# Moving the iota constants used by the one-hot compares into spare columns of PSUM banks 4, 5 and 6

A Trainium2 kernel in raw Bass, reviewed for correctness before it was run.

## The reference

~~~python
import numpy as np
import jax
import jax.numpy as jnp
def _softmax(x, axis=-1):
    return jax.nn.softmax(x, axis=axis)
def _gelu(x):
    return jax.nn.gelu(x, approximate=True)
def _silu(x):
    return jax.nn.silu(x)
def _sigmoid(x):
    return jax.nn.sigmoid(x)
def _layernorm(x, axis=-1, eps=1e-05):
    m = jnp.mean(x, axis=axis, keepdims=True)
    v = jnp.var(x, axis=axis, keepdims=True)
    return (x - m) / jnp.sqrt(v + eps)
def _scatter_add(tgt, idx, src, axis=0):
    return tgt.at[idx].add(src)
def _segment_sum(src, seg, n):
    return jax.ops.segment_sum(src, seg, n)
kernel_name = 'mk_gnn_preln_d2_gnn_r32_a7ceda'
def setup_inputs(seed: int=0):
    np.random.seed(seed)
    _w = jnp.asarray
    def _rec_inputs():
        import jax
        import jax.numpy as jnp
        _gk = jax.random.key(seed)
        x = -0.0002117 + 1 * jax.random.normal(jax.random.fold_in(_gk, 1), (3125, 256), jnp.float32)
        _s = jax.random.randint(jax.random.fold_in(_gk, 2), (25000,), 0, 3125, jnp.int32)
        _d = jax.random.randint(jax.random.fold_in(_gk, 3), (25000,), 0, 3125, jnp.int32)
        _loop = jnp.arange(3125, dtype=jnp.int32)
        src = jnp.concatenate([_s, _d, _loop])
        dst = jnp.concatenate([_d, _s, _loop])
        _o = jnp.argsort(dst, stable=True)
        src = src[_o]
        dst = dst[_o]
        edge_weight = jax.random.uniform(jax.random.fold_in(_gk, 12), (53125,), jnp.float32, 0.0, 1)
        return (x, src, dst, edge_weight)
    x, src, dst, edge_weight = _rec_inputs()
    def _L0_gnn_setup():
        import jax, jax.numpy as jnp
        import numpy as np
        N_NODES = 3125
        N_EDGES = 100000
        C = 256
        key = jax.random.key(seed)
        k1, k2, k3, k4 = jax.random.split(key, 4)
        x = jax.random.normal(k1, (N_NODES, C), dtype=jnp.float32)
        edge_weight = jax.random.uniform(k2, (N_EDGES,), dtype=jnp.float32)
        row = jax.random.randint(k3, (N_EDGES,), 0, N_NODES)
        col = jax.random.randint(k4, (N_EDGES,), 0, N_NODES)
        edge_index = jnp.stack([row, col]).astype(jnp.int64)
        return {'x': x, 'edge_weight': edge_weight, 'edge_index': edge_index}
    _L0_gnn_all = _L0_gnn_setup()
    _L0_gnn_in = {k: v for k, v in _L0_gnn_all.items() if k in ()}
    del _L0_gnn_all
    def _L1_gnn_setup():
        import jax, jax.numpy as jnp
        import numpy as np
        ALPHA = 0.2
        LN_EPS = 1e-05
        def _gat_layer(x, src, dst, W, b, a, g, beta, N, concat):
            h = x @ W.T + b
            d = W.shape[0]
            s_src = h @ a[:d]
            s_dst = h @ a[d:]
            score = s_src[src] + s_dst[dst]
            e = jnp.exp(-jax.nn.leaky_relu(score, ALPHA))
            h_prime = jax.ops.segment_sum(e[:, None] * h[dst], src, num_segments=N)
            mu = jnp.mean(h_prime, axis=-1, keepdims=True)
            var = jnp.var(h_prime, axis=-1, keepdims=True)
            h_prime = (h_prime - mu) * jax.lax.rsqrt(var + LN_EPS) * g + beta
            return jax.nn.elu(h_prime) if concat else h_prime
        key = jax.random.key(seed)
        ks = jax.random.split(key, 13)
        N, E, F, D, H = (50000, 25000, 256, 64, 8)
        S = 0.02
        inp = {'embeds': jax.random.normal(ks[0], (N, F), dtype=jnp.float32), 'W_heads': jax.random.normal(ks[1], (H, D, F), dtype=jnp.float32) * S, 'b_heads': jax.random.normal(ks[2], (H, D), dtype=jnp.float32) * S, 'a_heads': jax.random.normal(ks[3], (H, 2 * D), dtype=jnp.float32) * S, 'g_heads': jnp.ones((H, D), dtype=jnp.float32), 'beta_heads': jnp.zeros((H, D), dtype=jnp.float32), 'W_out': jax.random.normal(ks[4], (F, D * H), dtype=jnp.float32) * S, 'b_out': jax.random.normal(ks[5], (F,), dtype=jnp.float32) * S, 'a_out': jax.random.normal(ks[6], (2 * F,), dtype=jnp.float32) * S, 'g_out': jnp.ones((F,), dtype=jnp.float32), 'beta_out': jnp.zeros((F,), dtype=jnp.float32), 'edge_index': jax.random.randint(ks[7], (2, E), 0, N, dtype=jnp.int32)}
        return inp
    _L1_gnn_all = _L1_gnn_setup()
    _L1_gnn_in = {k: v for k, v in _L1_gnn_all.items() if k in ('W_heads', 'b_heads', 'a_heads', 'g_heads', 'beta_heads', 'W_out', 'b_out', 'a_out', 'g_out', 'beta_out')}
    del _L1_gnn_all
    return {'x': x, 'src': src, 'dst': dst, 'edge_weight': edge_weight, 'L1_gnn_W_heads': _L1_gnn_in['W_heads'], 'L1_gnn_b_heads': _L1_gnn_in['b_heads'], 'L1_gnn_a_heads': _L1_gnn_in['a_heads'], 'L1_gnn_g_heads': _L1_gnn_in['g_heads'], 'L1_gnn_beta_heads': _L1_gnn_in['beta_heads'], 'L1_gnn_W_out': _L1_gnn_in['W_out'], 'L1_gnn_b_out': _L1_gnn_in['b_out'], 'L1_gnn_a_out': _L1_gnn_in['a_out'], 'L1_gnn_g_out': _L1_gnn_in['g_out'], 'L1_gnn_beta_out': _L1_gnn_in['beta_out']}
def reference(x, src, dst, edge_weight, L1_gnn_W_heads, L1_gnn_b_heads, L1_gnn_a_heads, L1_gnn_g_heads, L1_gnn_beta_heads, L1_gnn_W_out, L1_gnn_b_out, L1_gnn_a_out, L1_gnn_g_out, L1_gnn_beta_out):
    import jax
    import jax.numpy as jnp
    def _L0_gnn_ref(x, edge_weight, edge_index):
        import jax, jax.numpy as jnp
        import numpy as np
        N_NODES = 3125
        N_EDGES = 100000
        C = 256
        n = x.shape[0]
        c_half = x.shape[-1] // 2
        row, col = (edge_index[0], edge_index[1])
        ones = jnp.ones(edge_index.shape[1], dtype=x.dtype)
        deg_row = jax.ops.segment_sum(ones, row, num_segments=n)
        deg_col = jax.ops.segment_sum(ones, col, num_segments=n)
        w = edge_weight[:, None]
        msg_fwd = w * x[col, :c_half]
        x_fwd = jax.ops.segment_sum(msg_fwd, row, num_segments=n)
        x_fwd = x_fwd / jnp.clip(deg_row, 1.0)[:, None]
        msg_bwd = w * x[row, c_half:]
        x_bwd = jax.ops.segment_sum(msg_bwd, col, num_segments=n)
        x_bwd = x_bwd / jnp.clip(deg_col, 1.0)[:, None]
        return jnp.concatenate([x_fwd, x_bwd], axis=-1)
    def _L1_gnn_ref(embeds, W_heads, b_heads, a_heads, g_heads, beta_heads, W_out, b_out, a_out, g_out, beta_out, edge_index):
        import jax, jax.numpy as jnp
        import numpy as np
        ALPHA = 0.2
        LN_EPS = 1e-05
        def _gat_layer(x, src, dst, W, b, a, g, beta, N, concat):
            h = x @ W.T + b
            d = W.shape[0]
            s_src = h @ a[:d]
            s_dst = h @ a[d:]
            score = s_src[src] + s_dst[dst]
            e = jnp.exp(-jax.nn.leaky_relu(score, ALPHA))
            h_prime = jax.ops.segment_sum(e[:, None] * h[dst], src, num_segments=N)
            mu = jnp.mean(h_prime, axis=-1, keepdims=True)
            var = jnp.var(h_prime, axis=-1, keepdims=True)
            h_prime = (h_prime - mu) * jax.lax.rsqrt(var + LN_EPS) * g + beta
            return jax.nn.elu(h_prime) if concat else h_prime
        N = embeds.shape[0]
        src, dst = (edge_index[0], edge_index[1])
        H = W_heads.shape[0]
        heads = [_gat_layer(embeds, src, dst, W_heads[i], b_heads[i], a_heads[i], g_heads[i], beta_heads[i], N, concat=True) for i in range(H)]
        x = jnp.concatenate(heads, axis=1)
        out = _gat_layer(x, src, dst, W_out, b_out, a_out, g_out, beta_out, N, concat=False)
        return jax.nn.elu(out)
    edge_index = jnp.stack([src, dst])
    h = jnp.maximum(_layernorm(x, axis=-1), 0.0)
    x = x + _L0_gnn_ref(h, edge_weight, edge_index)
    h = jnp.maximum(_layernorm(x, axis=-1), 0.0)
    x = x + _L1_gnn_ref(h, L1_gnn_W_heads, L1_gnn_b_heads, L1_gnn_a_heads, L1_gnn_g_heads, L1_gnn_beta_heads, L1_gnn_W_out, L1_gnn_b_out, L1_gnn_a_out, L1_gnn_g_out, L1_gnn_beta_out, edge_index)
    return x
_drawn_inputs = setup_inputs
def setup_inputs(seed=0):
    import zlib
    import numpy as np
    out = dict(_drawn_inputs(seed))
    spreads = {'L1_gnn_g_heads': (1.0, 0.2),
     'L1_gnn_beta_heads': (0.0, 0.1),
     'L1_gnn_g_out': (1.0, 0.2),
     'L1_gnn_beta_out': (0.0, 0.1)}
    factors = {'L1_gnn_a_heads': 8.0, 'L1_gnn_a_out': 22.837}
    for name, (base, spread) in spreads.items():
        noise = np.random.default_rng([zlib.crc32(name.encode()), seed]).standard_normal(out[name].shape)
        drawn = base * np.exp(spread * noise) if base else spread * noise
        out[name] = jnp.asarray(drawn.astype(out[name].dtype))
    for name, factor in factors.items():
        out[name] = (out[name] * factor).astype(out[name].dtype)
    return out
~~~

## The kernel before

This version passed the check below.

Parts that the change does not touch are left out, as marked.

~~~python
import concourse.bass as bass
from concourse import mybir
from contextlib import ExitStack
F32 = mybir.dt.float32
I32 = mybir.dt.int32
BF16 = mybir.dt.bfloat16
FP16 = mybir.dt.float16
U16 = mybir.dt.uint16
ALU = mybir.AluOpType
ACT = mybir.ActivationFunctionType
AX = mybir.AxisListType
P = 128
N = 3125
C = 256
HALF = C // 2
E = 53125
HEADS, D = 8, 64
HD = HEADS * D
T = -(-N // P)
LAST = N - (T - 1) * P
COLS = 420
FULL = E // COLS
TAIL = E - FULL * COLS
GP = 2
GROUPS = (E + T * (GP * P - 1)) // (GP * P)
CHUNKS = GROUPS * GP
QUAD = 4
QUADS = CHUNKS // QUAD
UNROLL = 4
SLOTS = UNROLL * QUAD
TILE_AT = 4
ROUNDS = CHUNKS // SLOTS
W1 = HD + HEADS
W2 = C + 1
BATCH = 10
BATCHES = COLS // BATCH
CUT = (0, 14 * SLOTS, CHUNKS)
WIDEST = max(CUT[1], CHUNKS - CUT[1])
SPREAD = 52
RING = 2
FIELDS = 6 * P
SLOT_W = BATCH * (FIELDS + WIDEST) // 2
BLOCK = 5
HEAD_BLOCKS = [range(t, min(T, t + 4)) for t in range(0, T, 4)]
EPS = 1e-5
ALPHA = 0.2
GROUP = GP * P
def tiles_done(groups):
    return sum(1 for t in range(T) if (E + (t + 1) * (GROUP - 1)) // GROUP <= groups)
FIRST = next(q for q in range(QUADS) if tiles_done(2 * q + 2))
BLOCKS = [range(tiles_done(2 * q), tiles_done(2 * q + 2)) for q in range(FIRST, QUADS)]
SUMS0 = 6
assert tiles_done(GROUPS) == T and all(1 <= len(b) <= 2 for b in BLOCKS) and len(BLOCKS) < 16
assert CHUNKS % SLOTS == 0 and CHUNKS <= 512 and P * COLS >= E and FULL < P and COLS % BATCH == 0
assert SLOT_W <= 12 * HD and T % BLOCK == 0 and all(c % 2 == 0 for c in CUT)
def build(nc, x, src, dst, edge_weight, W_heads, b_heads, a_heads, g_heads, beta_heads,
          W_out, b_out, a_out, g_out, beta_out, out):
    ctx = ExitStack()
    with ctx:
        def sb(name, shape, dt=F32):
            return ctx.enter_context(nc.sbuf_tensor(name, shape, dt))
        def sem(name):
            return ctx.enter_context(nc.semaphore(name))
        ctx.enter_context(nc.allow_non_contiguous_dma(reason="small weight vectors"))
        bank = [ctx.enter_context(nc.psum_tensor(f"bank{i}", [P, 512], F32)) for i in range(8)]
        turned = [bank[i][:, 0:QUAD * P // 2].bitcast(BF16) for i in range(2)]
        table_a = nc.dram_tensor("table_a", (T * P, HALF), F32, kind="Internal").ap()
        table_b = nc.dram_tensor("table_b", (T * P, HALF), F32, kind="Internal").ap()
        table_1 = nc.dram_tensor("table_1", (T * P, W1), F32, kind="Internal").ap()
        table_2 = nc.dram_tensor("table_2", (T * P, W2), F32, kind="Internal").ap()
        iota_f = sb("iota_f", [P, 512])
        iota_lane = sb("iota_lane", [P, P], BF16)
        iota_chunk = sb("iota_chunk", [P, CHUNKS], FP16)
        row_i = sb("row_i", [P, 1], I32)
        row_f = sb("row_f", [P, 1])
        ident = sb("ident", [P, P])
        ident_bf = sb("ident_bf", [P, P], BF16)
        before = sb("before", [P, P])
        ones = sb("ones", [P, COLS])
        eps = sb("eps", [P, 1])
        scratch = sb("scratch", [P, 12 * HD])
        def carve(at, a, b):
            return scratch[:, at:at + a * b].rearrange("p (a b) -> p a b", a=a)
        in_tile = scratch[:, 0:T * COLS // 2].bitcast(BF16).rearrange("p (t c) -> p t c", t=T)
        msg = carve(0, 2 * QUAD, HD)
        square = carve(0, 8, HD)
        neg_exp = carve(4 * HD, 2, HD)
        final = carve(6 * HD, 4, C)
        prep = scratch[:, T * COLS // 2:T * COLS // 2 + 2 * COLS].bitcast(I32)
        ohT = scratch[:, 8 * HD:9 * HD].bitcast(BF16).rearrange("p (a b) -> p a b", a=2)
        featT = carve(10 * HD, 2, HD)
        off_by = carve(10 * HD, 2 * QUAD, P)
        scratch2 = sb("scratch2", [P, 7 * COLS])
        def row_of(n, width=COLS):
            return scratch2[:, n * COLS:n * COLS + width]
        lo_i, tile_f, pos, pos_i = row_of(0).bitcast(I32), row_of(1), row_of(2), row_of(3).bitcast(I32)
        rank = row_of(4, 2 * COLS).rearrange("p (a c) -> p a c", a=2)
        mask_now = row_of(6).bitcast(BF16).rearrange("p (a c) -> p a c", a=2)
        s_odd, s_node = row_of(4, WIDEST), row_of(5, WIDEST)
        iota_i = row_of(2, 512).bitcast(I32)
        stage = row_of(0, 2 * W1).rearrange("p (a c) -> p a c", a=2)
        at = 2 * W1
        head_mean = scratch2[:, at:at + T * HEADS].rearrange("p (t h) -> p t h", h=HEADS)
        head_var = scratch2[:, at + T * HEADS:at + 2 * T * HEADS].rearrange("p (t h) -> p t h", h=HEADS)
        xs = sb("xs", [P, T, C])
        work = sb("work", [P, T, HD])
        stats = sb("stats", [P, T, 6])
        mv = sb("mv", [P, T, 2])
        rstd = sb("rstd", [P, T])
        nbias = sb("nbias", [P, T])
        norm = work[:, :, 0:C]
        acc = {"S": work[:, :, C:C + HALF + 1], "D": work[:, :, 0:HALF + 1]}
        s_src1 = sb("s_src1", [P, T, HEADS])
        s_src2 = sb("s_src2", [P, T, 1])
        s_rest = [scratch[:, 9 * HD + i * T * HEADS:9 * HD + (i + 1) * T * HEADS].rearrange("p (t h) -> p t h", h=HEADS) for i in range(2)]
        given = sb("given", [P, 15, COLS])
        nat = {"src": given[:, 0, :].bitcast(I32), "dst": given[:, 1, :].bitcast(I32)}
        nat_w = given[:, 2, :]
        def pairs(row, dt):
            return given[:, row, :].bitcast(dt).rearrange("p (c two) -> p c two", two=2)
        bits = [prep[:, 0:COLS], prep[:, COLS:2 * COLS], given[:, 14, :].bitcast(I32)]
        w_part = [pairs(3 + f, BF16) for f in range(3)]
        lane = {"S": pairs(6, BF16), "D": pairs(10, BF16)}
        chunk = {"S": pairs(7, FP16), "D": pairs(11, FP16)}
        half_index = {"S": pairs(8, FP16), "D": pairs(12, FP16)}
        odd_and_lo = {"S": given[:, 9, :], "D": given[:, 13, :]}
        count = sb("count", [P, T])
        cap_i = sb("cap_i", [P, T], I32)
        cap = sb("cap", [P, T])
        cap_sum = sb("cap_sum", [P, T])
        first = sb("first", [P, T])
        pad_at = sb("pad_at", [P, 1])
        group_no = sb("group_no", [P, 2])
        tile_of = sb("tile_of", [P, 2])
        group_tile = {o: sb(f"group_tile_{o}", [1, TILE_AT + GROUPS], I32) for o in "SD"}
        sort_ring = sb("sort_ring", [P, BATCH * FIELDS // 2])
        def ring_field(slot, f, dt=BF16):
            a = (scratch if slot == 0 else sort_ring)[:, f * BATCH * P // 2:(f + 1) * BATCH * P // 2]
            return a.bitcast(dt).rearrange("p (j c) -> p j c", c=P)
        oh_lane = [ring_field(r, 0) for r in range(RING)]
        oh_w = [[ring_field(r, 1 + f) for f in range(3)] for r in range(RING)]
        oh_i2 = [ring_field(r, 4) for r in range(RING)]
        oh_i1 = [ring_field(r, 5, FP16) for r in range(RING)]
        s_lo = {o: sb(f"s_lo_{o}", [P, CHUNKS]) for o in "SD"}
        s_idx = {o: sb(f"s_idx_{o}", [P, CHUNKS], I32) for o in "SD"}
        s_w = {o: sb(f"s_w_{o}", [P, CHUNKS]) for o in "SD"}
        rdeg = sb("rdeg", [P, T, 1])
        rows_near = sb("rows_near", [P, SLOTS // 2, W1])
        rows_far = given[:, :, :].rearrange("p a c -> p (a c)")[:, 0:SLOTS // 2 * W1].rearrange("p (a c) -> p a c", c=W1)
        rows0 = rows_near[:, :, :].rearrange("p a c -> p (a c)")[:, 0:SLOTS * (HALF + 1)].rearrange("p (a c) -> p a c", c=HALF + 1)
        chunk_rows = rows_near[:, :, :].rearrange("p a c -> p (a c)")[:, SLOTS * (HALF + 1):SLOTS * (HALF + 1) + BATCH * WIDEST // 2]
        oh_chunk = [a.bitcast(BF16).rearrange("p (j c) -> p j c", c=WIDEST) for a in (scratch[:, BATCH * FIELDS // 2:SLOT_W], chunk_rows)]
        def sum0(g):
            return bank[4 + g // 2 % 3][:, g % 2 * (HALF + 1):(g % 2 + 1) * (HALF + 1)]
        def scores1(t):
            return bank[7 if t % 2 else 1][:, 0:2 * HEADS]
        def row_slots(a, n):
            return (rows_near if a < SLOTS // 2 else rows_far)[:, a % (SLOTS // 2):a % (SLOTS // 2) + n, :]
# ... lines 159 to 272 left out
        def _(sp):
# ... lines 274 to 291 left out
            for table, half in ((table_a, 0), (table_b, 1)):
                sp.dma_start(table.rearrange("(t p) c -> p t c", p=P),
                             work[:, :, half * HALF:(half + 1) * HALF]).then_inc(tab_ab, 16)
            sp.wait_ge(edges_sorted, 4)
            sp.dma_start(bias["1"], b_heads.rearrange("h d -> (h d)").partition_broadcast(P)).then_inc(q_gains, 16)
# ... lines 297 to 312 left out
        def _(pool):
            nc.gpsimd.iota(iota_i[:, :], pattern=[[1, 512]], base=0, channel_multiplier=0).then_inc(iota_made, 1)
            nc.gpsimd.iota(row_i[:, :], pattern=[[0, 1]], base=0, channel_multiplier=1).then_inc(iota_made, 1)
            nc.gpsimd.memset(xs[:, T - 1, :], 0.0).then_inc(pad_row, 1)
# ... lines 317 to 322 left out
            def gather_layer0(phase, order, table):
                for c in range(CHUNKS):
                    if c in CUT:
                        pool.wait_ge(edges_sorted, phase * 2 + CUT.index(c) + 1)
                    pool.wait_ge(chunks_summed, phase * CHUNKS + c + 1)
                    gather(table, rows0[:, c % SLOTS, 0:HALF], order, c)
            def gather_layer1(o, table, width):
                for c in range(CHUNKS):
                    if c >= SLOTS and o == "1":
                        pool.wait_ge(msg_ready[o], c + 1 - SLOTS)
                    elif c >= SLOTS:
                        pool.wait_ge(sum_ready[o], (c - SLOTS) // GP + 1)
                    gather(table, row_slots(c % SLOTS, 1)[:, 0, 0:width], "S", c)
            linked = [0]
# ... lines 337 to 341 left out
            def both(a):
                return a.unsqueeze(2).to_broadcast([P, COLS, 2])
            def weight_parts():
                a, b = given[:, 10, :], given[:, 11, :]
# ... lines 346 to 374 left out
            for n in range(len(HEAD_BLOCKS) + 3):
                if 2 <= n < len(HEAD_BLOCKS) + 2:
                    pool.wait_ge(head_scales, n - 1)
                    for t in HEAD_BLOCKS[n - 2]:
                        y = work[:, t, :].rearrange("p (h d) -> p h d", h=HEADS)
                        nc.gpsimd.tensor_tensor(y, y, head_var[:, t, :].unsqueeze(2).to_broadcast([P, HEADS, D]), ALU.mult).then_inc(head_normed, 1)
                if n < len(HEAD_BLOCKS):
                    pool.wait_ge(head_sum, n + 1)
                    for t in HEAD_BLOCKS[n]:
                        y = work[:, t, :].rearrange("p (h d) -> p h d", h=HEADS)
                        nc.gpsimd.tensor_tensor(y, y, head_mean[:, t, :].unsqueeze(2).to_broadcast([P, HEADS, D]), ALU.subtract).then_inc(centred, 1)
                if n >= 3:
                    for t in HEAD_BLOCKS[n - 3]:
# ... lines 388 to 395 left out
        def _(act):
# ... lines 397 to 404 left out
            def scale_rows(o, phase, q):
                for k in range(QUAD):
                    c, slot = q * QUAD + k, (q * QUAD + k) % SLOTS
                    act.wait_ge(gathered[slot], 16 * (phase * ROUNDS + c // SLOTS + 1))
                    nc.scalar.activation(rows0[:, slot, 0:HALF], rows0[:, slot, 0:HALF], ACT.Copy,
                                         scale=s_w[o][:, c:c + 1]).then_inc(rows_scaled, 1)
            def normalise(t):
# ... lines 412 to 459 left out
            def attend(o):
                heads = HEADS if o == "1" else 1
                def one_hots(q, u):
# ... lines 463 to 465 left out
                    for k in range(QUAD):
                        last = nc.scalar.activation(off_by[:, side + k, :], iota_f[:, 0:P], ACT.Abs, scale=-1.0,
                                                    bias=s_lo["S"][:, bass.ds(q * QUAD + k, 1)])
                    last.then_inc(off_made[o], 1)
# ... lines 470 to 549 left out
        def _(pe):
# ... lines 551 to 577 left out
            for k in range(4):
                nc.tensor.matmul(bank[5][:, 0:16], bh_col[:, k:k + 1].to_broadcast([P, P]), ah[:, k * 16:(k + 1) * 16],
                                 start=(k == 0), stop=(k == 3))
            for k in range(2):
                last = nc.tensor.matmul(bank[5][:, 16:18], bo_col[:, k:k + 1].to_broadcast([P, P]), ao[:, k:k + 3:2],
                                        start=(k == 0), stop=(k == 1))
            last.then_inc(pe_chain, 1)
# ... lines 585 to 598 left out
            def sum_rows(o, phase, q):
                pe.wait_ge(oh_ready[o], q + 1)
                for k in range(QUAD):
                    c = q * QUAD + k
                    g, slot = c // GP, c % SLOTS
                    if k == 0:
                        pe.wait_ge(sum_free[o], g + QUAD // GP)
                    pe.wait_ge(rows_scaled, phase * CHUNKS + c + 1)
                    nc.tensor.matmul(sum0(g), oh[:, slot, :], rows0[:, slot, :],
                                     start=(k % GP == 0), stop=(k % GP == GP - 1)).then_inc(chunks_summed, 1)
            pe.wait_ge(w_evac, 1)
            for b in range(BATCHES):
# ... lines 611 to 669 left out
                    last.then_inc(dense_psum["2"], 1)
            def dense_2():
                for n in range(len(HEAD_BLOCKS) + 2):
                    if n < len(HEAD_BLOCKS):
                        head_transposes(n)
                    if n >= 2:
                        head_dense(n - 2)
            def attend(o):
                heads, width = (HEADS, HD) if o == "1" else (1, C)
                def transposed(q, u):
                    pe.wait_ge(oh_ready[o], q + 1)
                    for k in range(QUAD):
                        upper = oh[:, u % UNROLL * QUAD + k, :].bitcast(BF16)[:, 1:2 * P:2]
                        last = nc.tensor.transpose(turned[u % 2][:, k * P:(k + 1) * P], upper, ident_bf[:, :])
                    last.then_inc(ohT_psum[o], 1)
                def source_scores(q, u, tiles):
                    pe.wait_ge(ohT_ready[o], q + 1)
                    if q == 0:
                        pe.wait_ge(s_split, int(o))
                    for k in range(QUAD):
                        for f in range(3):
                            last = nc.tensor.matmul(bank[2 + u % 2][:, k * heads:(k + 1) * heads], ohT[:, u % 2, k * P:(k + 1) * P],
                                                    s_parts[:, f, bass.ds(tiles[k // 2], 1), 0:heads].rearrange("p t h -> p (t h)"),
                                                    start=(f == 0), stop=(f == 2))
                    last.then_inc(ssrc_ready[o], 1)
                def sums(q, u):
                    for k in range(QUAD):
                        if k % GP == 0:
                            pe.wait_ge(sum_free[o], q * 2 + (k // GP + 1))
                        pe.wait_ge(msg_ready[o], q * QUAD + (k + 1))
                        m = msg[:, u % 2 * QUAD + k, 0:width]
                        if o == "1":
                            lanes, rows = oh[:, u * QUAD + k, :], m
                        else:
                            lanes, rows = m[:, 0:P], row_slots(u * QUAD + k, 1)[:, 0, 0:width]
                        mm = nc.tensor.matmul(bank[4 + u % 2 * 2 + k // GP][:, 0:width], lanes, rows,
                                              start=(k % GP == 0), stop=(k % GP == GP - 1))
                        if k % GP == GP - 1:
                            mm.then_inc(sum_ready[o], 1)
                def turn(i):
                    n = 2 * UNROLL if not isinstance(i, int) or i < ROUNDS - 1 else 2 * UNROLL - 2
                    tiles = tile_numbers(mybir.EngineType.PE, "S", i * (2 * UNROLL) + (TILE_AT + 2), n)
                    for u in range(UNROLL):
                        q = i * UNROLL + u
                        if not isinstance(i, int) or q + 1 < QUADS:
                            source_scores(i * UNROLL + (u + 1), u + 1, tiles[2 * u:2 * u + 2])
                        if not isinstance(i, int) or q + 2 < QUADS:
                            transposed(i * UNROLL + (u + 2), u + 2)
                        sums(q, u)
                transposed(0, 0)
                transposed(1, 1)
                source_scores(0, 0, tile_numbers(mybir.EngineType.PE, "S", TILE_AT, 2))
                turn(0)
                for i in range(1, ROUNDS - 1):
                    turn(i)
                turn(ROUNDS - 1)
            pe.wait_ge(dense_dve["1"], T)
            attend("1")
            dense_2()
            pe.wait_ge(dense_dve["2"], T)
            attend("2")
        @block.vector
        def _(dve):
            v = nc.vector
            linked = [0]
            def link(ins):
                linked[0] += 1
                ins.then_inc(dve_chain, 1)
                dve.wait_ge(dve_chain, linked[0])
            v.memset(nat["src"][:, :], T * P).then_inc(q_pad, 1)
            v.memset(nat["dst"][:, :], T * P).then_inc(q_pad, 1)
            v.memset(nat_w[:, :], 0.0).then_inc(q_pad, 1)
            v.memset(ah[:, :], 0.0).then_inc(q_pad, 1)
            v.memset(ones[:, :], 1.0)
            v.memset(eps[:, :], EPS)
            v.memset(rows0[:, :, HALF:HALF + 1], 1.0)
            for o in "SD":
                v.memset(group_tile[o][0:1, 0:TILE_AT], 0)
            dve.wait_ge(iota_made, 2)
            link(v.tensor_copy(iota_f[:, :], iota_i[:, :]))
            link(v.tensor_copy(row_f[:, :], row_i[:, :]))
            link(v.tensor_scalar(pad_at[:, :], row_f[:, :], float(-FULL), 0.0, ALU.add, ALU.max))
            link(v.tensor_scalar(pad_at[:, :], pad_at[:, :], float(COLS), float(P * CHUNKS + 1), ALU.mult, ALU.add))
            v.tensor_copy(group_no[:, 0:1], row_f[:, :])
            v.tensor_scalar(group_no[:, 1:2], row_f[:, :], float(P), None, ALU.add)
            v.tensor_copy(iota_lane[:, :], iota_i[:, 0:P])
            v.tensor_copy(iota_chunk[:, :], iota_i[:, 0:CHUNKS])
            v.tensor_scalar(ident[:, :], iota_f[:, 0:P], row_f[:, :], None, ALU.is_equal)
            v.tensor_scalar(ident_bf[:, :], iota_f[:, 0:P], row_f[:, :], None, ALU.is_equal)
            link(v.tensor_scalar(before[:, :], iota_f[:, 0:P], row_f[:, :], None, ALU.is_gt))
            dve.sem_inc(consts_made, 1)
            dve.sem_inc(chunks_summed, SLOTS)
            dve.sem_inc(col_free, RING)
            for o in "SD":
                dve.sem_inc(sum_free[o], SUMS0)
            def tile_statistics(t):
                v.bn_stats(stats[:, bass.ds(t, 1), :].rearrange("p t c -> p (t c)"),
                           xs[:, bass.ds(t, 1), :].rearrange("p t c -> p (t c)")).then_inc(stats_ready, 1)
            def tile_moments(t, before):
                dve.wait_ge(stats_ready, t + (before + 1))
                v.bn_aggr(mv[:, t, :], stats[:, t, :]).then_inc(moments_ready, 1)
            def scales(n, a, b):
                dve.wait_ge(std_ready, n + 1)
                link(v.reciprocal(rstd[:, a:b], rstd[:, a:b]))
                v.scalar_tensor_tensor(out=nbias[:, a:b], in0=mv[:, a:b, 0], scalar=-1.0, in1=rstd[:, a:b],
                                       op0=ALU.mult, op1=ALU.mult).then_inc(nb_ready, 1)
            def at_t(a, t):
                return a[:, bass.ds(t, 1), :].rearrange("p t c -> p (t c)")
            def split_key(key):
                link(v.tensor_scalar(lo_i[:, :], key, 7, None, ALU.logical_shift_right))
                link(v.tensor_copy(tile_f[:, :], lo_i[:, :]))
            def index_bits(key, other):
                v.tensor_scalar(bits[0], other, 1, None, ALU.logical_shift_right)
                v.tensor_scalar(bits[1], other, 1, 7, ALU.bitwise_and, ALU.logical_shift_left)
                v.tensor_scalar(bits[2], key, P - 1, None, ALU.bitwise_and).then_inc(bits_made, 1)
            def count_tile(t, mask):
                v.tensor_scalar(mask, tile_f[:, :], float(t), 0.0, ALU.is_equal, ALU.add,
                                accum_out=count[:, t:t + 1]).then_inc(counted, 1)
            def rank_tile(t, mask, before, between=None):
                side = t % 2
                v.tensor_tensor_scan(rank[:, side, :], ones[:, :], mask, first[:, t:t + 1], ALU.mult, ALU.add).then_inc(ranked, 1)
                if between:
                    between()
                dve.wait_ge(ranked, before + t + 1)
                return v.copy_predicated(pos[:, :], mask.bitcast(U16), rank[:, side, :])
            def mask_tile(t):
                v.tensor_scalar(mask_now[:, t % 2, :], tile_f[:, :], float(t), None, ALU.is_equal).then_inc(masked, 1)
            def rank_tile_again(t, before):
                dve.wait_ge(masked, t + 1)
                return rank_tile(t, mask_now[:, t % 2, :], before, (lambda: mask_tile(t + 1)) if t + 1 < T else None)
            def first_positions(n):
                dve.wait_ge(offsets, n + 1)
                link(v.tensor_scalar(cap[:, :], bank[7][:, 0:T], float(GP * P - 1), None, ALU.add))
                link(v.tensor_copy(cap_i[:, :], cap[:, :]))
                link(v.tensor_scalar(cap_i[:, :], cap_i[:, :], 8, None, ALU.logical_shift_right))
                link(v.tensor_copy(cap[:, :], cap_i[:, :]))
                link(v.tensor_tensor_scan(cap_sum[:, :], ones[:, 0:T], cap[:, :], 0.0, ALU.mult, ALU.add))
                link(v.tensor_sub(first[:, :], cap_sum[:, :], cap[:, :]))
                link(v.scalar_tensor_tensor(out=first[:, :], in0=first[:, :], scalar=float(GP * P), in1=bank[6][:, 0:T],
                                            op0=ALU.mult, op1=ALU.add))
                for j in range(2):
                    last = v.tensor_scalar(pos[:, 0:T], cap_sum[:, :], group_no[:, j:j + 1], 0.0, ALU.is_le, ALU.add,
                                           accum_out=tile_of[:, j:j + 1])
                    link(last)
                v.tensor_scalar(tile_of[:, :], tile_of[:, :], float(T - 1), None, ALU.min).then_inc(tiles_found, 1)
                link(v.tensor_scalar(pos[:, :], iota_f[:, 0:COLS], pad_at[:, :], None, ALU.add))
            def chunks_and_lanes(o, n, last):
                if last is not None:
                    link(last)
                link(v.tensor_scalar(pos[:, :], pos[:, :], -1.0, None, ALU.add))
                link(v.tensor_copy(pos_i[:, :], pos[:, :]))
                link(v.tensor_scalar(lo_i[:, :], pos_i[:, :], P - 1, None, ALU.bitwise_and))
                link(v.tensor_copy(lane[o], lo_i[:, :].unsqueeze(2).to_broadcast([P, COLS, 2])))
                link(v.tensor_scalar(lo_i[:, :], pos_i[:, :], 7, None, ALU.logical_shift_right))
                link(v.tensor_copy(chunk[o], lo_i[:, :].unsqueeze(2).to_broadcast([P, COLS, 2])))
                dve.wait_ge(tiles_in_row, n + 1)
                v.tensor_copy(group_tile[o][0:1, TILE_AT:], bank[7][0:1, 2 * P:2 * P + GROUPS])
            def place_batch(part, o, h, b):
                n, width = part * BATCHES + b, CUT[h + 1] - CUT[h]
                slot, cols = n % RING, slice(b * BATCH, (b + 1) * BATCH)
                def two(a):
                    return a.rearrange("p j (c two) -> p j c two", two=2)
                def along(a, w):
                    return a[:, cols, :].unsqueeze(2).to_broadcast([P, BATCH, w // 2, 2])
                def across(a, w):
                    return a.rearrange("p (c two) -> p c two", two=2).unsqueeze(1).to_broadcast([P, BATCH, w // 2, 2])
                dve.wait_ge(col_free, n + 1)
                v.tensor_tensor(two(oh_lane[slot]), across(iota_lane[:, :], P), along(lane[o], P), ALU.is_equal).then_inc(lane_ready, 1)
                v.tensor_tensor(two(oh_chunk[slot][:, :, 0:width]), across(iota_chunk[:, CUT[h]:CUT[h + 1]], width),
                                along(chunk[o], width), ALU.is_equal)
                dve.wait_ge(lane_ready, n + 1)
                for f in range(3):
                    v.tensor_tensor(two(oh_w[slot][f]), two(oh_lane[slot]), along(w_part[f], P), ALU.mult)
                v.tensor_tensor(two(oh_i1[slot]), two(oh_lane[slot]), along(half_index[o], P), ALU.mult).then_inc(col_ready, 1)
            def merge(part, o, h):
                at, to = CUT[h], CUT[h + 1]
                odd, node = s_odd[:, 0:to - at], s_node[:, 0:to - at]
                dve.wait_ge(col_free, RING + (part + 1) * BATCHES)
                link(v.tensor_scalar(node, bank[2][:, at:to], -1.0, None, ALU.add))
                link(v.tensor_scalar(odd, node, float(P), None, ALU.is_ge))
                v.scalar_tensor_tensor(out=s_idx[o][:, at:to], in0=bank[1][:, at:to], scalar=2.0, in1=odd, op0=ALU.mult, op1=ALU.add)
                v.tensor_copy(s_w[o][:, at:to], bank[0][:, at:to])
                link(v.scalar_tensor_tensor(out=s_lo[o][:, at:to], in0=odd, scalar=-float(P), in1=node, op0=ALU.mult, op1=ALU.add))
                dve.sem_inc(edges_sorted, 1)
            def one_hots(o, phase, q):
                dve.wait_ge(chunks_summed, phase * CHUNKS + q * QUAD + QUAD)
                v.tensor_tensor(oh[:, q * QUAD % SLOTS:q * QUAD % SLOTS + QUAD, :],
                                iota_f[:, 0:P].unsqueeze(1).to_broadcast([P, QUAD, P]),
                                s_lo[o][:, q * QUAD:(q + 1) * QUAD].unsqueeze(2).to_broadcast([P, QUAD, P]),
                                ALU.is_equal).then_inc(oh_ready[o], 1)
            def add_group(o, acc, tile, g, psum, banks):
                dve.wait_ge(sum_free[o], g + banks)
                a = acc[:, bass.ds(tile, 1), :].rearrange("p t c -> p (t c)")
                v.tensor_add(a, a, psum).then_inc(sum_free[o], 1)
            def add_sums(o, phase, q, tiles):
                dve.wait_ge(chunks_summed, SLOTS + phase * CHUNKS + QUAD * (q + 1))
                for j in range(2):
                    g = q * 2 + j
                    add_group(o, acc[o], tiles[j], g, sum0(g), SUMS0)
            def layer0(o, phase, between):
                one_hots(o, phase, 0)
                for q in range(QUADS + 2):
                    if q % 4 == 0:
                        tiles = tile_numbers(mybir.EngineType.DVE, o, TILE_AT + 2 * q - 4, min(8, GROUPS + 4 - 2 * q))
                    if q + 1 < QUADS:
                        one_hots(o, phase, q + 1)
                    if q >= 2:
                        add_sums(o, phase, q - 2, tiles[q % 4 * 2:q % 4 * 2 + 2])
                    part, po, h, b = part_beside(phase, q)
                    if b is not None:
                        place_batch(part, po, h, b)
                        if b == BATCHES - 1:
                            merge(part, po, h)
                    between(q)
            def degrees(o, a, b):
                link(v.tensor_scalar(rdeg[:, a:b, :], acc[o][:, a:b, HALF:HALF + 1], 1.0, None, ALU.max))
                link(v.reciprocal(rdeg[:, a:b, :], rdeg[:, a:b, :]))
            def add_means(o, half, a, b):
                mean = acc[o][:, a:b, 0:HALF]
                link(v.tensor_tensor(mean, mean, rdeg[:, a:b, :].to_broadcast([P, b - a, HALF]), ALU.mult))
                link(v.tensor_tensor(half[:, a:b, :], half[:, a:b, :], mean, ALU.add))
            dve.wait_ge(q_edges["src"], 32)
            split_key(nat["src"])
            for t in range(T):
                count_tile(t, in_tile[:, t, :])
            dve.wait_ge(q_edges["dst"], 32)
            index_bits(nat["src"], nat["dst"])
            first_positions(0)
            for t in range(T):
                last = rank_tile(t, in_tile[:, t, :], 0)
            chunks_and_lanes("S", 0, last)
            split_key(nat["dst"])
            dve.wait_ge(q_x, 32)
            dve.wait_ge(fields_made, 1)
            for b in range(BATCHES):
                for t in range(2 * b, min(T, 2 * b + 2)):
                    tile_statistics(t)
                    count_tile(t, mask_now[:, t % 2, :])
                for t in range(max(0, 2 * b - 2), min(T, 2 * b)):
                    tile_moments(t, 0)
                if b == 14:
                    index_bits(nat["dst"], nat["src"])
                if b == 15:
                    scales(0, 0, T)
                if b == 16:
                    first_positions(1)
                    mask_tile(0)
                if 17 <= b < 17 + T:
                    last = rank_tile_again(b - 17, T)
                if b == 16 + T:
                    link(last)
                place_batch(0, "S", 0, b)
            merge(0, "S", 0)
            chunks_and_lanes("D", 1, None)
            dve.wait_ge(acc_zeroed, 1)
            dve.wait_ge(pe_chain, 1)
            dve.wait_ge(fields_made, 2)
            layer0("S", 0, lambda q: None)
            dve.wait_ge(acc_zeroed, 2)
            def dense(o, width, ns, s_src, landed, t):
                dve.wait_ge(dense_psum[o], t + 1)
                if t >= 2:
                    dve.wait_ge(landed[t % 2], 16 * (t // 2))
                psum = bank[2 + t % 2] if o == "1" else bank[4 + t % 4]
                v.tensor_tensor(stage[:, t % 2, 0:width], psum[:, 0:width], bias[o], ALU.add)
                s = scores1(t) if o == "1" else psum[:, width:width + 2]
                b_s = bah if o == "1" else bao
                v.tensor_tensor(s_src[:, t, :], s[:, 0:ns], b_s[:, 0:ns], ALU.add)
                v.tensor_tensor(stage[:, t % 2, width:width + ns], s[:, ns:2 * ns], b_s[:, ns:2 * ns], ALU.add).then_inc(dense_dve[o], 1)
            def block_rows(n):
                a, b = BLOCKS[n].start, BLOCKS[n].stop
                dve.wait_ge(sum_free["D"], SUMS0 + 2 * (FIRST + n + 1))
                degrees("D", a, b)
                add_means("D", xs[:, :, HALF:C], a, b)
                for t in BLOCKS[n]:
                    tile_statistics(t)
                for t in BLOCKS[n]:
                    tile_moments(t, T)
            def beside_rows(q):
# ... lines 949 to 951 left out
                if q >= 60 and q % 4 == 0 and (q - 60) // 4 < T // BLOCK:
                    t = (q - 60) // 4 * BLOCK
                    add_means("S", xs[:, :, 0:HALF], t, t + BLOCK)
                n = q - FIRST - 2
                if n == 0:
# ... lines 957 to 967 left out
            def attend(o):
# ... lines 969 to 990 left out
                def messages(q, u):
                    dve.wait_ge(e_ready[o], q + 1)
                    for k in range(QUAD):
# ... lines 994 to 997 left out
                        else:
                            ins = v.tensor_tensor(m.rearrange("p (h d) -> p h d", h=heads),
                                                  row.rearrange("p (h d) -> p h d", h=heads),
                                                  e.unsqueeze(2).to_broadcast([P, heads, D]), ALU.mult)
                        ins.then_inc(msg_ready[o], 1)
                def add_groups(q, u, tiles):
# ... lines 1004 to 1091 left out
_INS = ["x", "src", "dst", "edge_weight", "L1_gnn_W_heads", "L1_gnn_b_heads", "L1_gnn_a_heads", "L1_gnn_g_heads",
        "L1_gnn_beta_heads", "L1_gnn_W_out", "L1_gnn_b_out", "L1_gnn_a_out", "L1_gnn_g_out", "L1_gnn_beta_out"]
def kernel(**inputs):
# ... lines 1095 to 1100 left out
    for name in _INS:
        a = _np.ascontiguousarray(inputs[name])
        arrays[f"in_{name}"] = a
        args.append(nc.dram_tensor(f"in_{name}", a.shape, _mybir.dt.from_np(a.dtype), kind="ExternalInput").ap())
    args.append(nc.dram_tensor("out_x", (N, C), _mybir.dt.float32, kind="ExternalOutput").ap())
# ... lines 1106 to 1108 left out
~~~

## The change

The one-hot compares on the Vector engine read two SBUF operands each, an iota row and a key. The change keeps the three iota rows in PSUM columns that the layer-0 sums leave unused, so that each of these compares has only one SBUF input and stays off the read interface shared with GpSimd. The bf16 and fp16 rows are first built in an SBUF staging tensor, `pairs_made`, and then copied as whole fp32 words, so that PSUM receives only 4-byte elements.

~~~diff
--- before.py
+++ after.py
@@ -68,10 +68,13 @@
         table_b = nc.dram_tensor("table_b", (T * P, HALF), F32, kind="Internal").ap()
         table_1 = nc.dram_tensor("table_1", (T * P, W1), F32, kind="Internal").ap()
         table_2 = nc.dram_tensor("table_2", (T * P, W2), F32, kind="Internal").ap()
         iota_f = sb("iota_f", [P, 512])
-        iota_lane = sb("iota_lane", [P, P], BF16)
-        iota_chunk = sb("iota_chunk", [P, CHUNKS], FP16)
+        pairs_made = sb("pairs_made", [P, (P + CHUNKS) // 2])
+        beyond = GP * (HALF + 1)
+        iota_sum = bank[4][:, beyond:beyond + P]
+        chunk_pairs, lane_pairs = bank[5][:, beyond:beyond + CHUNKS // 2], bank[6][:, beyond:beyond + P // 2]
+        iota_chunk, iota_lane = chunk_pairs.bitcast(FP16), lane_pairs.bitcast(BF16)
         row_i = sb("row_i", [P, 1], I32)
         row_f = sb("row_f", [P, 1])
         ident = sb("ident", [P, P])
         ident_bf = sb("ident_bf", [P, P], BF16)
@@ -751,10 +754,13 @@
             link(v.tensor_scalar(pad_at[:, :], row_f[:, :], float(-FULL), 0.0, ALU.add, ALU.max))
             link(v.tensor_scalar(pad_at[:, :], pad_at[:, :], float(COLS), float(P * CHUNKS + 1), ALU.mult, ALU.add))
             v.tensor_copy(group_no[:, 0:1], row_f[:, :])
             v.tensor_scalar(group_no[:, 1:2], row_f[:, :], float(P), None, ALU.add)
-            v.tensor_copy(iota_lane[:, :], iota_i[:, 0:P])
-            v.tensor_copy(iota_chunk[:, :], iota_i[:, 0:CHUNKS])
+            v.tensor_copy(iota_sum, iota_i[:, 0:P])
+            v.tensor_copy(pairs_made[:, 0:P // 2].bitcast(BF16), iota_i[:, 0:P])
+            link(v.tensor_copy(pairs_made[:, P // 2:].bitcast(FP16), iota_i[:, 0:CHUNKS]))
+            v.tensor_copy(lane_pairs, pairs_made[:, 0:P // 2])
+            v.tensor_copy(chunk_pairs, pairs_made[:, P // 2:])
             v.tensor_scalar(ident[:, :], iota_f[:, 0:P], row_f[:, :], None, ALU.is_equal)
             v.tensor_scalar(ident_bf[:, :], iota_f[:, 0:P], row_f[:, :], None, ALU.is_equal)
             link(v.tensor_scalar(before[:, :], iota_f[:, 0:P], row_f[:, :], None, ALU.is_gt))
             dve.sem_inc(consts_made, 1)
@@ -853,9 +859,9 @@
                 dve.sem_inc(edges_sorted, 1)
             def one_hots(o, phase, q):
                 dve.wait_ge(chunks_summed, phase * CHUNKS + q * QUAD + QUAD)
                 v.tensor_tensor(oh[:, q * QUAD % SLOTS:q * QUAD % SLOTS + QUAD, :],
-                                iota_f[:, 0:P].unsqueeze(1).to_broadcast([P, QUAD, P]),
+                                iota_sum.unsqueeze(1).to_broadcast([P, QUAD, P]),
                                 s_lo[o][:, q * QUAD:(q + 1) * QUAD].unsqueeze(2).to_broadcast([P, QUAD, P]),
                                 ALU.is_equal).then_inc(oh_ready[o], 1)
             def add_group(o, acc, tile, g, psum, banks):
                 dve.wait_ge(sum_free[o], g + banks)
~~~

## The check

The check is the build for the chip, then a run in the instruction-level simulator with its race detector on. The run must end, and the outputs must be finite and agree with the reference within bounds. The ways it can end:

A. it passes
B. a data race: two accesses to the same memory (SBUF, PSUM or DRAM) that nothing orders, a PSUM bank conflict among them
C. a semaphore race: a wait that different increments can meet, or an increment or clear that is not ordered with a wait and can change what the wait sees
D. deadlock or hang: instructions wait on each other for ever, whether the build finds the cycle, the simulator stops, or the run times out
E. NaN or inf turns up in an output or on the way
F. wrong values: finite, but they differ from the reference by more than the check allows
G. a read of memory that was never written or still holds another tile's data, or an access out of bounds
H. the build refuses the kernel: no space, an operand or instruction that the hardware rules do not allow, or a check of the builder such as low-precision accumulation
I. the chip stops the program with an error

## The review, before the run

**Sizes.** T = 25, GROUPS = 59500 // 256 = 232, CHUNKS = 464, QUADS = 116, and `beyond` = 2·129 = 258. `iota_sum` is bank 4 columns 258..385. `chunk_pairs` is bank 5 columns 258..489. `lane_pairs` is bank 6 columns 258..321. All fit in 512 columns, and `sum0(g)` uses columns 0..257, so no bytes overlap with the layer-0 sums.

**Operand rules.** The PSUM writes are fp32, as the Trainium skill's PSUM page requires of VectorE. Each compare has one PSUM input; `lane`, `chunk` and `s_lo` are in SBUF. Reading PSUM as bf16 or fp16 is allowed. Safe.

**Values.** The high half of each packed word is an odd integer in bf16 or fp16 (at most 127 and 463). The word is therefore a normal fp32 number and an fp32 copy keeps its bits. Safe.

**Ordering of the constants.** The second `pairs_made` write is linked, and the DVE is in order, so both halves are complete before the copies. The later `link(... before ...)` precedes every use. Safe.

**Lifetime.** `start=True` clears written-bits over the bank, not data, and nothing accumulates on the iota columns. `attend` overwrites columns 0..511 of these banks, but only after layer 0 has finished with the constants. The weight transposes in the left-out PE lines could also touch these banks; that is not visible.

**Bank sharing between engines.** This deserves the least trust. The Trainium skill's PSUM page says that a TensorE write and a VectorE read in the same bank and quadrant collide even at disjoint columns, so ordering is needed per bank.

The old code kept to that. Both groups of quad q sit in bank 4 + q % 3. The PE takes the whole bank with `pe.wait_ge(sum_free[o], g + QUAD // GP)` at k == 0. The DVE reads the sums only after `dve.wait_ge(chunks_summed, SLOTS + phase * CHUNKS + QUAD * (q + 1))`. Elsewhere, `scores1` and the layer-1 sums alternate whole banks.

Now `one_hots` reads bank 4 for every q. Its only wait is `chunks_summed >= phase * CHUNKS + q * QUAD + QUAD`. With the preset of SLOTS = 16, that proves only that quads up to q-4 are done.

In DVE order, `one_hots(q+1)` follows `add_sums(q-3)`, so quads up to q-2-1 are done. Quads q-2, q-1 and q may still be in flight, since their one-hots are already released. Three consecutive quads cover banks 4, 5 and 6, so one of them always writes bank 4.

- At the start, `one_hots(1)` needs `chunks_summed >= 8`, which the preset already meets. The PE may begin quad 0 in bank 4 on `oh_ready >= 1`, `sum_free >= 2` (preset 6) and `rows_scaled`. Nothing orders the two.
- In steady state, `add_sums(0)` raises `sum_free` to 8. That releases PE quad 3 into bank 4, while `one_hots(4)` comes next or nearly next on the DVE and reads bank 4. Its wait for 20 is already met.

The placement work has the same problem. During layer 0, `place_batch` reads bank 6 through `iota_lane` and bank 5 through `iota_chunk`. Its only waits are on `col_free` and `lane_ready`, which follow the sort matmuls and its own lane compare, not the layer-0 sums that the PE issues after the counted batch. The PE writes banks 5 and 6 for quads 1 and 2 mod 3.

Before layer 0, the PE also writes `bank[5][:, 0:18]`, and bank 6 receives the offsets that `first_positions` reads. The second offsets may coincide with place batches that read bank 6.

No semaphore was added, so nothing closes these pairs. Disjoint columns do not help under a bank-level check.

**Semaphores and hangs.** Increment counts are unchanged apart from one more `link`, which counts itself. There is no new wait on another engine, so no new cycle. Values would agree if bank conflicts were ignored, which is the main route to a pass.

Chances: A 9, B 84, C 1, D 1, E 1, F 1, G 1, H 1, I 1.

Forecast: B

## The result

The version failed with a data race.

~~~text
PsumBankConflict: PSUM bank conflict (core 0): DVE READ(bank5) and the earlier PE WRITE(bank5) both use PSUM bank 5, partitions 0-31, and nothing orders them: the earlier instruction is PE instruction #42 and engine DVE is only synchronized with PE instructions through #4. Two engines may not access one 2048-byte PSUM bank within the same 32-partition quadrant at the same time, reads included and whether or not their bytes overlap (here partitions 0-127 on PE and 0-127 on DVE): the bank is one single-ported RAM per partition and the hardware does not arbitrate. On trn2 the NEFF runs to completion and NRT reports TRAINIUM_NC_ERROR_TYPE_PSUM_COLLISION (NRT_EXEC_COMPLETED_WITH_ERR, code 1004), a colliding read can return corrupted data and a colliding Activation or DVE write is mostly dropped; measured for every pairing of a PE write, an Activation read or write and a DVE read or write in one block, clean across quadrants and across banks. Order the two with a semaphore wait, or put them on different banks. (neuron-cc's scheduler fences such pairs, in a pass concourse does not run; Tile serializes the accesses to each PSUM bank.)
Prior Instruction I-14984 :  PE Matmult out=[dt.float32@bank5_set+16:[[512, 128], [1, 2]]] in=[dt.float32@ao_set+1:[[4, 128], [2, 2]], dt.float32@bo_col_set+1:[[2, 128], [0, 128]]] start_tensor_calc=False stop_tensor_calc=True tile_size=(128, 128) tile_position=(0, 0)  update:S[pe_chain]++1
Current Instruction I-43483 : DVE TensorTensor out=[dt.bfloat16@scratch_set+7680:[[12288, 128], [240, 10], [1, 224]]] in=[dt.float16@bank5_set+516:[[1024, 128], [0, 10], [1, 224]], dt.float16@given_set+5880:[[12600, 128], [2, 10], [0, 112], [1, 2]]] op=AluOpType.is_equal 
~~~

## The repair

A later version passed the same check. Against the failing version:

~~~diff
--- before.py
+++ after.py
@@ -64,22 +64,20 @@
         ctx.enter_context(nc.allow_non_contiguous_dma(reason="small weight vectors"))
         bank = [ctx.enter_context(nc.psum_tensor(f"bank{i}", [P, 512], F32)) for i in range(8)]
         turned = [bank[i][:, 0:QUAD * P // 2].bitcast(BF16) for i in range(2)]
         table_a = nc.dram_tensor("table_a", (T * P, HALF), F32, kind="Internal").ap()
         table_b = nc.dram_tensor("table_b", (T * P, HALF), F32, kind="Internal").ap()
         table_1 = nc.dram_tensor("table_1", (T * P, W1), F32, kind="Internal").ap()
         table_2 = nc.dram_tensor("table_2", (T * P, W2), F32, kind="Internal").ap()
         iota_f = sb("iota_f", [P, 512])
         pairs_made = sb("pairs_made", [P, (P + CHUNKS) // 2])
-        beyond = GP * (HALF + 1)
-        iota_sum = bank[4][:, beyond:beyond + P]
-        chunk_pairs, lane_pairs = bank[5][:, beyond:beyond + CHUNKS // 2], bank[6][:, beyond:beyond + P // 2]
-        iota_chunk, iota_lane = chunk_pairs.bitcast(FP16), lane_pairs.bitcast(BF16)
+        iota_sum, pairs_kept = bank[3][:, 0:P], bank[3][:, P:P + (P + CHUNKS) // 2]
+        iota_lane, iota_chunk = pairs_kept[:, 0:P // 2].bitcast(BF16), pairs_kept[:, P // 2:].bitcast(FP16)
         row_i = sb("row_i", [P, 1], I32)
         row_f = sb("row_f", [P, 1])
         ident = sb("ident", [P, P])
         ident_bf = sb("ident_bf", [P, P], BF16)
         before = sb("before", [P, P])
         ones = sb("ones", [P, COLS])
         eps = sb("eps", [P, 1])
         scratch = sb("scratch", [P, 12 * HD])
         def carve(at, a, b):
@@ -749,23 +747,20 @@
             for o in "SD":
                 v.memset(group_tile[o][0:1, 0:TILE_AT], 0)
             dve.wait_ge(iota_made, 2)
             link(v.tensor_copy(iota_f[:, :], iota_i[:, :]))
             link(v.tensor_copy(row_f[:, :], row_i[:, :]))
             link(v.tensor_scalar(pad_at[:, :], row_f[:, :], float(-FULL), 0.0, ALU.add, ALU.max))
             link(v.tensor_scalar(pad_at[:, :], pad_at[:, :], float(COLS), float(P * CHUNKS + 1), ALU.mult, ALU.add))
             v.tensor_copy(group_no[:, 0:1], row_f[:, :])
             v.tensor_scalar(group_no[:, 1:2], row_f[:, :], float(P), None, ALU.add)
-            v.tensor_copy(iota_sum, iota_i[:, 0:P])
             v.tensor_copy(pairs_made[:, 0:P // 2].bitcast(BF16), iota_i[:, 0:P])
-            link(v.tensor_copy(pairs_made[:, P // 2:].bitcast(FP16), iota_i[:, 0:CHUNKS]))
-            v.tensor_copy(lane_pairs, pairs_made[:, 0:P // 2])
-            v.tensor_copy(chunk_pairs, pairs_made[:, P // 2:])
+            v.tensor_copy(pairs_made[:, P // 2:].bitcast(FP16), iota_i[:, 0:CHUNKS])
             v.tensor_scalar(ident[:, :], iota_f[:, 0:P], row_f[:, :], None, ALU.is_equal)
             v.tensor_scalar(ident_bf[:, :], iota_f[:, 0:P], row_f[:, :], None, ALU.is_equal)
             link(v.tensor_scalar(before[:, :], iota_f[:, 0:P], row_f[:, :], None, ALU.is_gt))
             dve.sem_inc(consts_made, 1)
             dve.sem_inc(chunks_summed, SLOTS)
             dve.sem_inc(col_free, RING)
             for o in "SD":
                 dve.sem_inc(sum_free[o], SUMS0)
             def tile_statistics(t):
@@ -854,19 +849,19 @@
                 link(v.tensor_scalar(node, bank[2][:, at:to], -1.0, None, ALU.add))
                 link(v.tensor_scalar(odd, node, float(P), None, ALU.is_ge))
                 v.scalar_tensor_tensor(out=s_idx[o][:, at:to], in0=bank[1][:, at:to], scalar=2.0, in1=odd, op0=ALU.mult, op1=ALU.add)
                 v.tensor_copy(s_w[o][:, at:to], bank[0][:, at:to])
                 link(v.scalar_tensor_tensor(out=s_lo[o][:, at:to], in0=odd, scalar=-float(P), in1=node, op0=ALU.mult, op1=ALU.add))
                 dve.sem_inc(edges_sorted, 1)
             def one_hots(o, phase, q):
                 dve.wait_ge(chunks_summed, phase * CHUNKS + q * QUAD + QUAD)
                 v.tensor_tensor(oh[:, q * QUAD % SLOTS:q * QUAD % SLOTS + QUAD, :],
-                                iota_sum.unsqueeze(1).to_broadcast([P, QUAD, P]),
+                                (iota_f[:, 0:P] if phase and q >= FIRST else iota_sum).unsqueeze(1).to_broadcast([P, QUAD, P]),
                                 s_lo[o][:, q * QUAD:(q + 1) * QUAD].unsqueeze(2).to_broadcast([P, QUAD, P]),
                                 ALU.is_equal).then_inc(oh_ready[o], 1)
             def add_group(o, acc, tile, g, psum, banks):
                 dve.wait_ge(sum_free[o], g + banks)
                 a = acc[:, bass.ds(tile, 1), :].rearrange("p t c -> p (t c)")
                 v.tensor_add(a, a, psum).then_inc(sum_free[o], 1)
             def add_sums(o, phase, q, tiles):
                 dve.wait_ge(chunks_summed, SLOTS + phase * CHUNKS + QUAD * (q + 1))
                 for j in range(2):
@@ -901,18 +896,21 @@
             dve.wait_ge(q_edges["dst"], 32)
             index_bits(nat["src"], nat["dst"])
             first_positions(0)
             for t in range(T):
                 last = rank_tile(t, in_tile[:, t, :], 0)
             chunks_and_lanes("S", 0, last)
             split_key(nat["dst"])
             dve.wait_ge(q_x, 32)
             dve.wait_ge(fields_made, 1)
+            dve.wait_ge(w_evac, 1)
+            v.tensor_copy(iota_sum, iota_f[:, 0:P])
+            link(v.tensor_copy(pairs_kept, pairs_made[:, :]))
             for b in range(BATCHES):
                 for t in range(2 * b, min(T, 2 * b + 2)):
                     tile_statistics(t)
                     count_tile(t, mask_now[:, t % 2, :])
                 for t in range(max(0, 2 * b - 2), min(T, 2 * b)):
                     tile_moments(t, 0)
                 if b == 14:
                     index_bits(nat["dst"], nat["src"])
                 if b == 15:
~~~

## Which parts matter

Each of these was run through the same check:

- only the part of the repair at lines 758 to 762 (from `v.tensor_copy(iota_sum, iota_i[:, 0:P])`) of the failing version: read memory that it had not written, or went out of bounds ("RuntimeError: Attempt to read data for psum tensor bank6 (id: 7) accessed memory that's uninitialized")
- only the part of the repair at lines 863 to 863 (from `iota_sum.unsqueeze(1).to_broadcast([P, QUAD, P]),`) of the failing version: failed with a data race, as before
- the repair without its part at lines 863 to 863 (from `iota_sum.unsqueeze(1).to_broadcast([P, QUAD, P]),`) of the failing version: failed with a data race ("PsumBankConflict: PSUM bank conflict (core 0): PE WRITE(bank3) and the earlier DVE READ(bank3) both use PSUM bank 3, partitions 0-31, and nothing orders them: the earlier instruction is DVE instruction #2044 and engine PE is only synchronized with DVE instructions through #2033. Two engines may not access one 2048-byte PSUM bank within the same 32-partition quadrant at the same time, reads included and whether or not their bytes overlap (here partitions 0-127 on DVE and 0-127 on PE): the bank is one single-ported RAM per partition and the hardware does n")
- the repair without its part at lines 910 to 910 (from `for b in range(BATCHES):`) of the failing version: failed with a data race, as before

## Why

**Cause.** The change puts constants into PSUM banks 4, 5 and 6, in columns the layer-0 sums do not use, and adds no ordering between DVE and PE. The columns are disjoint, but the banks are shared with PE, and ordering is needed per bank.

**The reported pair.** The PE instruction writes bank 5 at column 16, two wide, reads `bo_col` and `ao`, and updates `pe_chain`. It is the last bias product: `bank[5][:, 16:18]` with `last.then_inc(pe_chain, 1)`.

The DVE instruction reads fp16 elements of bank 5 from offset 516, which is fp32 column 258, the start of `chunk_pairs`. Its width of 224 is `CUT[1]` = 14·16, so h = 0. Its other input starts at element 5880 of `given` in fp16, which is fp32 2940 = 7·420: the start of `chunk["S"]`, hence b = 0. So this is the second compare in `place_batch(0, "S", 0, 0)`, the first batch.

The only wait in `place_batch` before that compare is `dve.wait_ge(col_free, n + 1)`, with n = 0, which the preset of `RING` = 2 already meets. The wait that would cover the bias products, `dve.wait_ge(pe_chain, 1)`, comes after the batch loop, just before `layer0("S", 0, ...)`. Hence DVE is synchronized with PE only through #4 while the write is #42. The old version was safe here because `iota_chunk` was in SBUF.

**Further pairs, by reading only.** `one_hots` reads bank 4 for every quad, while PE writes bank 4 for every third quad without ordering against that read. The placement during layer 0 reads banks 5 and 6 beside the sums. The run stopped at the first conflict and shows none of these.

**The repair.**
- The address lines move all three rows to bank 3. The merges read banks 0 to 2, the layer-0 sums use 4 to 6, and the offsets use 6 and 7. This removes the sharing with the bias products and the sums. It was not run alone.
- The lines at 910 fill bank 3 only after `dve.wait_ge(w_evac, 1)`. Without them the check fails with a data race again, so they are needed. That version has neither the fills nor the wait, so the run does not test the wait by itself. That message is not printed. Presumably earlier PE weight work uses bank 3, and PE itself waits on `w_evac` before the sort.
- The line at 863 switches to `iota_f` for phase 1 and q >= `FIRST`. T = 25 and GROUPS = 232 give `FIRST` = 103, since tile 0 is complete at 208 groups. Dense layer 1 uses `bank[2 + t % 2]`, so PE returns to bank 3 near the end of phase 1. Without this line the run fails on bank 3, PE write after DVE read #2044, with PE synchronized only through DVE #2033. The placement has left bank 3 well before: the gather needs `edges_sorted` = 4 at chunk 224, so the last merge must come by about quad 56.
- The lines at 758 to 762 drop the early fills. Alone they leave the reads in bank 6 without a writer, and the run reads uninitialized memory. They belong with the move.

The line at 863 alone fails as before, because it does not touch `place_batch`. Joining two copies into one `pairs_kept` copy and dropping the `link` on `pairs_made`, whose work later links do, are housekeeping.

The repair separates the accesses by bank and by order, so it is a cure and does not merely silence the check. Its price is that the last 13 quads of phase 1 read two SBUF inputs again.

**Not settled.** It is not shown who increments `w_evac`, nor which PE lines use bank 3 before `attend`. Moving only `dve.wait_ge(pe_chain, 1)` ahead of the batches was not run; by reading, it would leave the layer-0 pairs.

## On a chip

Yes, if the two accesses meet in time: the Trainium skill's PSUM page reports, measured on trn2, that a TensorE write and a VectorE read of one bank and quadrant raise `PSUM_COLLISION` (status 1004) even at disjoint columns, and that the read mostly returns wrong data. Whether the bias products and the first batch would actually overlap on a chip is not shown.

## The review in hindsight

The letter was right. The deciding step was to ask for ordering per bank: "Disjoint columns do not help under a bank-level check", with "No semaphore was added, so nothing closes these pairs."

The pair the tool reported was only brushed: "Before layer 0, the PE also writes `bank[5][:, 0:18]`". The review did not go on to match it with the first `place_batch`. The visible code points to that pair: batch 0 passes `col_free` on its preset, and `dve.wait_ge(pe_chain, 1)` stands after the batch loop. It does not settle it alone, because the PE lines behind the earlier waits on `offsets` and `tiles_in_row` are left out. The review spent its numbers on `one_hots` against the layer-0 sums instead. That argument holds by reading, but those instructions run later than the conflict found, and no run shows them.

The Lifetime paragraph looked at written-bits, at bytes overwritten in `attend` and at possible weight transposes, not at when PE uses each whole bank. That question, asked of bank 3, to which PE returns near the end of phase 1, is what the repair's line at 863 had to answer.

## What to carry to other kernels

When a constant moves from SBUF into spare columns of a PSUM bank, list every engine's access to that whole bank over the constant's entire life, early setup and later phases included. Each of those accesses by another engine in the same quadrants needs a semaphore order against the constant's fill and against each read of it, because disjoint columns do not prevent a conflict. For the fill and each new read, find the wait that covers the last earlier access to the bank by each other engine and check that it stands before them in the reader's program; then find the wait that holds each other engine's next access until they are done. A bank free in the middle of a kernel may still need a wait before its first fill and a switch away before its next user.
